# A change to a kernel

A Trainium2 kernel in raw Bass for eight cores. Each change is traced through the code before it is run; then its result is given, and at the end why.

## The inputs

From the reference program:

~~~python
kernel_name = 'mk_seq_postln_d1_jaxref_2048_223c92'
~~~

The reference program's inputs, by name, type and shape, before any split over the cores:

~~~text
L0_attn_x: float32 [4, 4096, 2048]
L0_attn_W_Q: float32 [2048, 1536]
L0_attn_W_K: float32 [2048, 1536]
L0_attn_W_V: float32 [2048, 1536]
L0_attn_W_O: float32 [1536, 2048]
L0_attn_FK0: float32 [1792, 32]
L0_attn_PK0: float32 [4, 8, 64]
L0_attn_FV0: float32 [1792, 32]
L0_attn_PV0: float32 [4, 8, 64]
L0_attn_FK1: float32 [1024, 64]
L0_attn_PK1: float32 [8, 8, 64]
L0_attn_FV1: float32 [1024, 64]
L0_attn_PV1: float32 [8, 8, 64]
L0_ffn_w_gate: float32 [2048, 8192]
L0_ffn_w_up: float32 [2048, 8192]
L0_ffn_w_down: float32 [8192, 2048]
~~~

## The kernel

This version passes the check below. Parts that the changes do not touch are left out, as marked.

~~~python
import numpy as np
import ml_dtypes
from collections import deque
from contextlib import ExitStack
import concourse.bass as bass
import concourse.mybir as mybir
from concourse.bass_utils import run_bass_kernel_spmd
F32 = mybir.dt.float32
BF16 = mybir.dt.bfloat16
U16 = mybir.dt.uint16
AF = mybir.ActivationFunctionType
ALU = mybir.AluOpType
D = 2048
T = 4096
NCK = 16
HPN = 12
FF = 8192
EPS = 1e-5
ORDER_A = (6, 7, 4, 5, 2, 3, 0, 1)
GA = []
for b_, L_ in enumerate(ORDER_A):
    if L_ % 2 == 0:
        GA += [(b_, "Q", i) for i in range(6)]
    GA += [(b_, "c", i) for i in range(2)] + [(b_, "K", i) for i in range(6)]
    GA += [(b_, "V", i) for i in range(8)]
NA = len(GA)
GA_OF = {g: n for n, g in enumerate(GA)}
UNITS = [(s, hp) for hp in range(6) for s in range(4)]
UNITS += [(s, hp) for hp in range(6, 12) for s in range(2)] + [(s, hp) for s in (2, 3) for hp in range(6, 12)]
UNIT_OF = {w: u for u, w in enumerate(UNITS)}
NU = len(UNITS)
FIRST = [0]
for s_, _ in UNITS:
    FIRST.append(FIRST[-1] + 8 * s_ + 5)
NSTEP = FIRST[-1]
STEP_UNIT = [u for u in range(NU) for _ in range(FIRST[u + 1] - FIRST[u])]
NTASK = 24
def task_of(u):
    return UNITS[u][1] if u < 36 else u - 24
def last_unit(a):
    return 4 * a + 3 if a < 6 else (2 * a + 13 if a < 12 else a + 24)
def pieces(n):
    s = UNITS[STEP_UNIT[n]][0]
    j = n - FIRST[STEP_UNIT[n]]
    if j < 8 * s:
        return ((j, 0, 512, 0),)
    own, oth = 8 * s, 8 * s + 4
    return (((own, 0, 512, 0),), ((oth, 0, 512, 0),),
            ((own + 1, 128, 384, 0), (own + 3, 384, 128, 384)),
            ((oth + 1, 128, 384, 0), (oth + 3, 384, 128, 384)),
            ((own + 2, 256, 256, 0), (oth + 2, 256, 256, 256)))[j - 8 * s]
def diagonal(n):
    d = n - FIRST[STEP_UNIT[n] + 1] + 5
    return d if d >= 0 else None
MASKED = []
for n_ in range(NSTEP):
    MASKED.append((MASKED[-1] if n_ else 0) + (diagonal(n_) is not None))
def wo_in(fm):
    return 2 if fm < 2 else (6 if fm < 8 else HPN)
WO_OFF = [0, 2048, 4096, 5888, 7680, 9472] + [11264 + 1024 * i for i in range(6)]
def wo_col(ho, fm):
    return WO_OFF[ho] + 128 * fm - (0 if ho < 2 else (256 if ho < 6 else 1024))
def n_atoms(item):
    return {"Q": 16, "K": 16, "V": 16, "wo": 0, "sum": 16, "ssq": 16}[item[0]] + (
        wo_in(item[2]) if item[0] == "wo" else 0)
LEAD = 100.0
def schedule(rate1=3.1, rate2=2.45, bonus=7.0):
    out, items = [], []
    base = deque()
    for tt in range(8):
        if tt % 2 == 0:
            base.extend(("Q", tt, i) for i in range(6))
        base.extend(("K", tt, i) for i in range(6))
        base.extend(("V", tt, i) for i in range(8))
    norms = deque()
    rows = deque()
    apps = deque()
    later = deque()
    resid = {}
    done = set()
    cur = [None, 0]
    now = [0]
    obq = deque(range(4))
    def emit(*w):
        out.append(w)
    def try_obload():
        while obq:
            s = obq[0]
            last = UNIT_OF[(s, 11)] if s < 3 else UNIT_OF[(3, 10)]
            if ("norm", last) not in done or ("V", 7, 7) not in done or (s == 3 and ("wo", 1, 15) not in done):
                return
            obq.popleft()
            emit("obload", s)
            later.append((now[0] + 24, s))
    def finished(it):
        done.add(it)
        kind = it[0]
        if it == ("Q", 6, 5):
            emit("woload", 0)
        if kind in "QKV" and it[2] == (7 if kind == "V" else 5):
            emit("store", kind, it[1])
        if it[:1] + it[2:] == ("V", 7):
            tt = it[1]
            if tt < 6:
                emit("xload", tt + 2)
            if tt == 6:
                emit("woload", 1)
            if tt == 7:
                emit("xres", 0)
                emit("xres", 1)
        if kind == "ssq":
            emit("rstd", it[1])
            if it[1] < 3:
                apps.append((now[0] + 2, "mr", it[1]))
                apps.extend((now[0] + 3 + 2 * fm, "app", it[1], fm) for fm in range(16))
            else:
                emit("mr", it[1])
        try_obload()
    def output(force=False):
        while later and (force or later[0][0] <= now[0]):
            s = later[0][1]
            if s >= 2 and (s not in resid or not (force or resid[s] + 24 <= now[0])):
                return
            later.popleft()
            base.extend(("wo", s, fm) for fm in range(16 if s < 3 else 8))
            if s < 3:
                base.extend((("sum", s), ("ssq", s)))
    def start():
        if base:
            cur[0] = base.popleft()
        else:
            return False
        cur[1] = 0
        items.append(cur[0])
        if cur[0][0] == "sum":
            for fm in range(4):
                emit("sq", cur[0][1], fm)
        return True
    def pump(q):
        while q > 0:
            if cur[0] is None and not start():
                return 0.0
            it = cur[0]
            emit("atom", len(items) - 1, cur[1])
            q -= 0.5 if it[0] == "V" and it[2] % 2 else 1.0
            if it[0] == "ssq" and cur[1] < 12:
                emit("sq", it[1], cur[1] + 4)
            cur[1] += 1
            if cur[1] == n_atoms(it):
                emit("evict", len(items) - 1)
                cur[0] = None
                finished(it)
        return q
    def until(what):
        while what not in done:
            pump(1.0)
    def late(force=False):
        while apps and (force or apps[0][0] <= now[0]):
            w = apps.popleft()
            emit(*w[1:])
            if w[1:] == ("app", 0, 15):
                emit("xres", 2)
                resid[2] = now[0]
            if w[1:] == ("app", 1, 15):
                emit("xres", 3)
                resid[3] = now[0]
            if w[1:] == ("app", 2, 15):
                emit("x1store", 2)
    def row(force=False):
        while rows and (force or rows[0][0] <= now[0]):
            u = rows.popleft()[1]
            emit("rows", u)
            emit("rstore", u)
            norms.append((now[0] + 10, u))
    def norm(force=False):
        while norms and (force or norms[0][0] <= now[0]):
            u = norms.popleft()[1]
            emit("norm", u)
            done.add(("norm", u))
            if u != NU - 1:
                emit("ostore", u)
            try_obload()
    def load(a):
        if a >= 6:
            until(("V", 2 * UNITS[last_unit(a)][0] + 1, 7))
        emit("load", a)
    def values(m):
        u = STEP_UNIT[m]
        if m == FIRST[u] and u > 0:
            pump(bonus)
        emit("av", m)
        if m == FIRST[u + 1] - 1:
            if u >= 3:
                while ("norm", u - 3) not in done:
                    row(True)
                    norm(True)
            emit("fo", u)
            rows.append((now[0] + 1, u))
            a = task_of(u)
            if last_unit(a) == u and a + 2 < NTASK:
                load(a + 2)
    load(0)
    load(1)
    pump(LEAD)
    credit = 0.0
    def mask(m):
        if diagonal(m) is not None:
            emit("mask", m)
    for n in range(0, NSTEP, 2):
        now[0] = n
        for m in (n, n + 1):
            emit("sc", m)
            emit("exp", m)
        if n:
            mask(n - 2)
            mask(n - 1)
        row()
        norm()
        late()
        output()
        rate = rate1 if ("V", 7, 7) not in done else rate2
        credit = pump(credit + 2 * rate)
        if n:
            values(n - 2)
            values(n - 1)
    late(True)
    mask(NSTEP - 2)
    mask(NSTEP - 1)
    values(NSTEP - 2)
    values(NSTEP - 1)
    while ("wo", 3, 7) not in done:
        now[0] += 1
        row()
        norm()
        output(True)
        pump(8.0)
        late(True)
    row(True)
    norm(True)
    base.extend(("wo", 3, fm) for fm in range(8, 16))
    base.extend((("sum", 3), ("ssq", 3)))
    until(("ssq", 3))
    return out, items
SCHED, ITEMS = schedule()
ITEM_OF = {it: i for i, it in enumerate(ITEMS)}
def build_program():
    nc = bass.Bass("TRN2", target_bir_lowering=False)
    st = ExitStack()
    E = st.enter_context
    dt = nc.dram_tensor
    xb = dt("xb", [8, 4, 128, 2048], F32, kind="ExternalInput").ap()
    w1q = dt("w1q", [128, 4608], F32, kind="ExternalInput").ap()
    w1k = dt("w1k", [128, 4608], F32, kind="ExternalInput").ap()
    w1v = dt("w1v", [128, 4608], F32, kind="ExternalInput").ap()
    w2q = dt("w2q", [6, 128, 2048], F32, kind="ExternalInput").ap()
    w2k = dt("w2k", [6, 128, 2048], F32, kind="ExternalInput").ap()
    w2v = dt("w2v", [6, 128, 2048], F32, kind="ExternalInput").ap()
    wf = dt("wf", [128, 1920], F32, kind="ExternalInput").ap()
    pb0 = dt("pb0", [64, 256], F32, kind="ExternalInput").ap()
    pb1 = dt("pb1", [128, 512], F32, kind="ExternalInput").ap()
    wo = dt("wo", [17, 128, 1024], F32, kind="ExternalInput").ap()
    wg = dt("wg", [64, 128, NCK * 128], F32, kind="ExternalInput").ap()
    wu = dt("wu", [64, 128, NCK * 128], F32, kind="ExternalInput").ap()
    wd = dt("wd", [16, 4, 128, 2048], F32, kind="ExternalInput").ap()
    msk = dt("msk", [128, 1536], BF16, kind="ExternalInput").ap()
    eyes = dt("eyes", [128, 256], BF16, kind="ExternalInput").ap()
    outT = dt("outT", [D, 2048], F32, kind="ExternalOutput").ap()
    kspill = dt("kspill", [HPN, 128, T], BF16, kind="Internal").ap()
    vspill = dt("vspill", [HPN, 128, 32 * 130], BF16, kind="Internal").ap()
    qspill = dt("qspill", [HPN, 128, 2048], BF16, kind="Internal").ap()
    ospill = dt("ospill", [4, HPN, 128, 512], BF16, kind="Internal").ap()
    rspill = dt("rspill", [NU, 1024], BF16, kind="Internal").ap()
    x1spill = dt("x1spill", [128, 16384], BF16, kind="Internal").ap()
    NCOL = 106208
    ar = E(nc.sbuf_tensor("ar", [128, NCOL], BF16))
    def A(off, cols, r0=0, rows=128):
        return ar[r0:r0 + rows, off:off + cols]
    w2v_o, w2k_o, w2q_o = 0, 12288, 24576
    xblk_o, st_o, ST = 36864, 53248, 10304
    psk_o, psv_o, psq_o = 73856, 80000, 86240
    e_o, fo_o, osp_o, sm_o, bc_o, msk_o = 89312, 94432, 97504, 99552, 101600, 104672
    w1q_o, w1k_o, w1v_o = st_o, st_o + 4608, st_o + 9216
    wf_o, pb0_o, pb1_o, cb_o = st_o + 13824, st_o + 15744, st_o + 16000, st_o + 16512
    wo_o, mom_o, sq_o, tmp1_o = 24576, 41984, 86240, 88288
    PSQ = (psq_o, e_o)
    OB = (0, 73856, 80000, 73856)
    XR = (45056, 16384)
    RC = 16384
    REG = (0, 16384, 32768, 63488, 79872)
    wring_o, NW = 53248, 5
    ab_o, s_o, mn_o = 49152, 96256, 98304
    sm32 = A(sm_o, 2048, rows=1).bitcast(F32)
    mean1 = E(nc.sbuf_tensor("mean1", [128, 128], BF16))
    eye = A(msk_o, 256)
    ps = E(nc.psum_tensor("ps", [128, 4096], F32))
    def bank(b, rows=128, cols=512, coff=0, r0=0):
        return ps[r0:r0 + rows, 512 * b + coff: 512 * b + coff + cols]
    def banks(b, n):
        return ps[:, b * 512:(b + n) * 512]
    S = lambda n: E(nc.semaphore(n))
    d_wq0, d_wq1, d_wf, d_wk, d_wv = S("d_wq0"), S("d_wq1"), S("d_wf"), S("d_wk"), S("d_wv")
    d_eye, d_wt2, d_mk, d_wo = S("d_eye"), [S("d_wt2%d" % i) for i in range(3)], S("d_mk"), S("d_wo")
    d_xp = [S("d_xp%d" % i) for i in range(3)]
    d_xb = [S("d_xb0"), S("d_xb1")]
    d_ks, d_vs, d_qs = [S("d_ks0"), S("d_ks1")], [S("d_vs0"), S("d_vs1")], [S("d_qs0"), S("d_qs1")]
    d_st = [S("d_st0"), S("d_st1")]
    d_os = [S("d_os%d" % i) for i in range(4)]
    d_rs, d_rl = [S("d_rs0"), S("d_rs1")], [S("d_rl%d" % i) for i in range(3)]
    d_ob, d_xr = [S("d_ob%d" % i) for i in range(4)], [S("d_xr0"), S("d_xr1")]
    d_w = [S("d_w%d" % i) for i in range(NW)]
    d_x1s = S("d_x1s")
    d_x1 = [S("d_x1%d" % i) for i in range(4)]
    d_so = [S("d_so0"), S("d_so1")]
    d_sl = [S("d_sl%d" % i) for i in range(4)]
    s_init, s_pg, s_ev = S("s_init"), S("s_pg"), S("s_ev")
    s_sc, s_exp, s_msk, s_av = S("s_sc"), S("s_exp"), S("s_msk"), S("s_av")
    s_fo, s_ln, s_rec, s_nm = S("s_fo"), S("s_ln"), S("s_rec"), S("s_nm")
    s_sq, s_ssq, s_mm, s_rs, s_t1, s_app = S("s_sq"), S("s_ssq"), S("s_mm"), S("s_rs"), S("s_t1"), S("s_app")
    s_dv, s_pc, s_si, s_h, s_hs = S("s_dv"), S("s_pc"), S("s_si"), S("s_h"), S("s_hs")
    s_r2, s_q2, s_st2, s_mom, s_ml = S("s_r2"), S("s_q2"), S("s_st2"), S("s_mom"), S("s_ml")
    s_t2, s_ap2, s_hl, s_xm = S("s_t2"), S("s_ap2"), S("s_hl"), S("s_xm")
    def f32(off, n):
        return A(off, 2 * n).bitcast(F32)
    def xblk(par):
        return A(xblk_o + par * 8192, 8192)
    def eslot(n):
        return A(e_o + (n % 5) * 1024, 1024)
    def fo(u):
        return A(fo_o + (u % 3) * 1024, 1024, rows=65)
    def rowb(u):
        return A(sm_o + (u % 2) * 1024, 1024, r0=32, rows=1)
    def bcast(u):
        return A(bc_o + (u % 3) * 1024, 1024, rows=64)
    def kslot(a, kt, hd):
        return A(st_o + (a % 2) * ST + kt * 128, 128, r0=64 * hd, rows=64)
    def vslot(a, kt, hd):
        return A(st_o + (a % 2) * ST + 4096 + kt * 130 + 65 * hd, 65)
    def qslot(u, hd):
        a = task_of(u)
        return A(st_o + (a % 2) * ST + 8256 + (512 * UNITS[u][0] if a < 12 else 0), 512, r0=64 * hd, rows=64)
    def psv(slot):
        return A(psv_o + slot * 3120, 3120)
    def c_buf(b, i):
        return A(cb_o + (b % 2) * 1024 + 512 * i, 512, rows=64 if i == 0 else 128)
    def xres(s, fm):
        return A(XR[s % 2] + fm * 512, 512)
    def sqs(s, fm):
        return A(sq_o + (fm % 4) * 512, 512)
    def ev_item(it):
        return NA + ITEM_OF[it] + 1
    def o_count(k, upto):
        return sum(1 for u in range(upto + 1) if u % 4 == k)
    def w1(base, i, kc):
        return A(base + kc * 256 + i * 128, 128) if i < 2 else A(base + 512 + kc * 512 + (i - 2) * 128, 128)
    def pe_first(t):
        for n, (b, kind, i) in enumerate(GA):
            L = ORDER_A[b]
            x_ = xblk(b % 2)
            g = bank(n % 8)
            def xc(kc, c0=0, w=512):
                return x_[:, kc * 512 + c0: kc * 512 + c0 + w]
            if b > 0 and (n == 0 or GA[n - 1][0] != b):
                t.wait_ge(d_xb[b % 2], 16 * ((b + 1) // 2 if b % 2 else b // 2))
            if n >= 8:
                t.wait_ge(s_ev, n - 7)
            if kind == "Q":
                if b == 0 and i == 0:
                    t.wait_ge(d_xp[0], 16)
                    t.wait_ge(d_wq0, 16)
                if b == 0 and i == 2:
                    t.wait_ge(d_xp[1], 32)
                    t.wait_ge(d_wq1, 16)
                nk = 2 if i < 2 else 8
                for kc in range(nk):
                    mm = t.matmul(g, w1(w1q_o, i, kc), xc(kc), start=(kc == 0), stop=(kc == nk - 1))
            elif kind == "c":
                if b == 0 and i == 0:
                    t.wait_ge(d_xp[2], 16)
                    t.wait_ge(d_wf, 48)
                lo, w, off = ((2, 64, wf_o), (8, 128, wf_o + 14 * 64))[i]
                for kc in range(lo, 16):
                    mm = t.matmul(bank(n % 8, rows=w), A(off + (kc - lo) * w, w), xc(kc),
                                  start=(kc == lo), stop=(kc == 15))
            elif kind == "K":
                if b == 0 and i == 0:
                    t.wait_ge(d_wk, 16)
                nk = 2 if i < 2 else 8
                for kc in range(nk - 1):
                    t.matmul(g, w1(w1k_o, i, kc), xc(kc), start=(kc == 0), stop=False)
                if i < 2:
                    t.wait_ge(s_ev, GA_OF[(b, "c", 0)] + 1)
                    t.matmul(g, A(pb0_o + i * 128, 128, rows=32), c_buf(b, 0)[0:32, :], start=False, stop=False)
                else:
                    t.wait_ge(s_ev, GA_OF[(b, "c", 1)] + 1)
                    t.matmul(g, A(pb1_o + (i - 2) * 128, 128, rows=64), c_buf(b, 1)[0:64, :],
                             start=False, stop=False)
                mm = t.matmul(g, w1(w1k_o, i, nk - 1), xc(nk - 1), start=False, stop=True)
            else:
                if b == 0 and i == 0:
                    t.wait_ge(d_wv, 16)
                ts, half = divmod(i, 2)
                nk, w = (2, 256) if half == 0 else (8, 512)
                off = w1v_o + 512 * half
                g = bank(n % 8, cols=w)
                for kc in range(nk - 1):
                    t.matmul(g, xc(kc, ts * 128, 128), A(off + kc * w, w), start=(kc == 0), stop=False)
                if half == 0:
                    t.matmul(g, c_buf(b, 0)[32:64, ts * 128:(ts + 1) * 128], A(pb0_o, 256, r0=32, rows=32),
                             start=False, stop=False, tile_position=(32, 0))
                else:
                    t.matmul(g, c_buf(b, 1)[64:128, ts * 128:(ts + 1) * 128], A(pb1_o, 512, r0=64, rows=64),
                             start=False, stop=False, tile_position=(64, 0))
                mm = t.matmul(g, xc(nk - 1, ts * 128, 128), A(off + (nk - 1) * w, w), start=False, stop=True)
            mm.then_inc(s_pg, 1)
    def values_out(slot, ts, h0, nh):
        return psv(slot).rearrange("p (h t j x) -> p h t j x", h=6, t=4, j=2)[:, h0:h0 + nh, ts, :, 0:64]
    def values_in(b, nh):
        return bank(b, cols=128 * nh).rearrange("p (h j x) -> p h j x", h=nh, j=2)
    def dve_first(v):
# ... lines 420 to 422 left out
        for n, (b, kind, i) in enumerate(GA):
# ... lines 424 to 428 left out
            elif kind == "c":
                ev = v.tensor_copy(c_buf(b, i), bank(n % 8, rows=64 if i == 0 else 128))
            elif kind == "K":
                if i == 0 and b >= 2:
# ... lines 433 to 440 left out
    def store_k(sy, slot, L, h0):
        sy.dma_start(out=kspill[h0:h0 + 6, :, L * 512:(L + 1) * 512].rearrange("h p x -> p h x"),
                     in_=A(psk_o + slot * 3072, 3072).rearrange("p (h x) -> p h x", h=6)).then_inc(d_ks[slot], 16)
    def store_v(sy, slot, L, h0):
        sy.dma_start(out=vspill[h0:h0 + 6, :, L * 520:(L + 1) * 520].rearrange("h p x -> p h x"),
                     in_=psv(slot).rearrange("p (h x) -> p h x", h=6)).then_inc(d_vs[slot], 16)
    def store_q(sy, slot, s, h0):
        sy.dma_start(out=qspill[h0:h0 + 6, :, s * 512:(s + 1) * 512].rearrange("h p x -> p h x"),
                     in_=A(PSQ[slot], 3072).rearrange("p (h x) -> p h x", h=6)).then_inc(d_qs[slot], 16)
    def sp_first(sy):
        sy.dma_start(out=A(msk_o, 1536), in_=msk).then_inc(d_mk, 16)
        for b, L in enumerate(ORDER_A):
            if L % 2 == 0:
                sy.wait_ge(s_ev, GA_OF[(b, "Q", 5)] + 1)
                store_q(sy, b // 2 % 2, L // 2, 0)
            sy.wait_ge(s_ev, GA_OF[(b, "K", 5)] + 1)
            store_k(sy, b % 2, L, 0)
            sy.wait_ge(s_ev, GA_OF[(b, "V", 7)] + 1)
            store_v(sy, b % 2, L, 0)
    def pool_first(p):
        def xpart(L, par, g0, g1):
            return p.dma_start(out=xblk(par)[:, g0 * 2048:g1 * 2048].rearrange("p (g n) -> p g n", g=g1 - g0),
                               in_=xb[L, g0:g1].rearrange("g p n -> p g n"))
# ... lines 464 to 469 left out
        p.dma_start(out=A(wf_o, 1920), in_=wf).then_inc(d_wf, 16)
        p.dma_start(out=A(pb0_o, 256, rows=64), in_=pb0).then_inc(d_wf, 16)
        p.dma_start(out=A(pb1_o, 512), in_=pb1).then_inc(d_wf, 16)
        p.dma_start(out=A(w1k_o, 4608), in_=w1k).then_inc(d_wk, 16)
# ... lines 474 to 482 left out
    def pe_attention(t):
        t.wait_ge(s_ev, NA)
        for what, *k in SCHED:
            if what == "sc":
                pe_scores(t, k[0])
            elif what == "av":
                pe_values(t, k[0])
            elif what == "atom":
                pe_atom(t, k[0], k[1])
    def pe_scores(t, n):
# ... lines 493 to 498 left out
        ps_ = pieces(n)
        for pi, (kt, q0, w, c0) in enumerate(ps_):
            for hd in range(2):
                mm = t.matmul(bank(2 * (n % 2) + hd, cols=w, coff=c0), kslot(a, kt, hd),
                              qslot(u, hd)[:, q0:q0 + w], start=True, stop=True, tile_position=(64 * hd, 0))
        mm.then_inc(s_sc, 1)
    def pe_values(t, n):
# ... lines 506 to 511 left out
        ps_ = pieces(n)
        for hd in range(2):
            for pi, (kt, q0, w, c0) in enumerate(ps_):
                mm = t.matmul(bank(6 + hd, rows=65, cols=w, coff=q0), vslot(task_of(u), kt, hd),
                              eslot(n)[:, hd * 512 + c0: hd * 512 + c0 + w], start=(n == FIRST[u]),
                              stop=(n == FIRST[u + 1] - 1 and pi == len(ps_) - 1))
        mm.then_inc(s_av, 1)
    def pe_atom(t, gi, j):
        it = ITEMS[gi]
# ... lines 521 to 560 left out
    def act_attention(a):
        a.wait_ge(d_qs[1], 32)
        for what, *k in SCHED:
            if what == "exp":
# ... lines 565 to 568 left out
                a.activation(eslot(n), banks(2 * (n % 2), 2), AF.Exp, scale=0.125).then_inc(s_exp, 1)
            elif what == "rows":
                u = k[0]
                a.wait_ge(s_fo, u + 1)
                if u > 0:
                    a.wait_ge(s_rec, u)
                a.activation(sm32, A(fo_o + (u % 3) * 1024, 1024, r0=64, rows=1), AF.Ln).then_inc(s_ln, 1)
                a.wait_ge(s_ln, u + 1)
                if u >= 2:
# ... lines 578 to 616 left out
    def dve_norm(v, u):
        if u == NU - 1:
            o = OB[3] + 11 * 512
        else:
            o = osp_o + (u % 4) * 512
            if u >= 4:
                v.wait_ge(d_os[u % 4], 16 * (u // 4))
        v.wait_ge(d_rl[u % 3], 16 * (u // 3 + 1))
        v.tensor_tensor(A(o, 512, rows=64), fo(u)[0:64, 0:512], bcast(u)[:, 0:512], ALU.mult)
        v.tensor_tensor(A(o, 512, r0=64, rows=64), fo(u)[0:64, 512:1024], bcast(u)[:, 512:1024],
                        ALU.mult).then_inc(s_nm, 1)
    def dve_mask(v, n):
        d = diagonal(n)
        kind = (0, 1, 0, 1, 2)[d]
        es = eslot(n).rearrange("p (h c x) -> p h c x", h=2, c=4)
        mk = A(msk_o + kind * 512, 512).rearrange("p (h c x) -> p h c x", h=2, c=2)
        v.wait_ge(s_exp, n + 1)
        if d < 2:
            es, mk = es[:, :, 0, :], mk[:, :, 0, :]
        elif d < 4:
            es = es[:, :, 0:4:3, :]
        else:
            es = es[:, :, 0:4:2, :]
        v.tensor_tensor(es, es, mk, ALU.mult).then_inc(s_msk, 1)
    def dve_evict(v, gi):
        it = ITEMS[gi]
        kind, b = it[0], 4 + gi % 2
        v.wait_ge(s_pg, NA + gi + 1)
        if kind == "Q":
            if it[2] == 0:
                v.wait_ge(d_qs[0], 16 * (2 + it[1] // 2))
            ev = v.tensor_copy(A(psq_o + it[2] * 512, 512), bank(b))
        elif kind == "K":
            if it[2] == 0:
                v.wait_ge(d_ks[it[1] % 2], 16 * (4 + it[1] // 2))
            ev = v.tensor_copy(A(psk_o + (it[1] % 2) * 3072 + it[2] * 512, 512), bank(b))
        elif kind == "V":
            if it[2] == 0:
                v.wait_ge(d_vs[it[1] % 2], 16 * (4 + it[1] // 2))
            h0, nh = (0, 4) if it[2] % 2 == 0 else (4, 2)
            ev = v.tensor_copy(values_out(it[1] % 2, it[2] // 2, h0, nh), values_in(b, nh))
        elif kind == "wo":
            _, s, fm = it
            if fm == 0:
                v.wait_ge(d_xr[s % 2], 16 * (s // 2 + 1))
            ev = v.tensor_tensor(xres(s, fm), bank(b), xres(s, fm), ALU.add)
        elif kind == "sum":
            s = it[1]
            if s > 0:
                v.wait_ge(s_app, 16 * s)
            v.tensor_copy(f32(mom_o, 512), bank(b)).then_inc(s_ev, 1)
            v.wait_ge(s_ev, ev_item(it))
            v.tensor_tensor(f32(mom_o + 1024, 512), f32(mom_o, 512), f32(mom_o, 512), ALU.mult).then_inc(s_mm, 1)
            return
        else:
            v.wait_ge(s_mm, 2 * it[1] + 1)
            ev = v.scalar_tensor_tensor(f32(mom_o + 1024, 512), bank(b), EPS, f32(mom_o + 1024, 512),
                                        ALU.add, ALU.subtract)
        ev.then_inc(s_ev, 1)
    def dve_app(v, s, fm):
        n = 16 * s + fm
        tmp = f32(tmp1_o, 512)
        if fm == 0:
            v.wait_ge(s_mm, 2 * s + 2)
        if n > 0:
            v.wait_ge(s_app, n)
        v.tensor_tensor(tmp, xres(s, fm), f32(mom_o + 2048, 512), ALU.mult).then_inc(s_t1, 1)
        v.wait_ge(s_t1, n + 1)
        dst = A(REG[0] + fm * 1024 + s * 512, 512) if s < 2 else xres(s, fm)
        v.tensor_tensor(dst, tmp, f32(mom_o, 512), ALU.subtract).then_inc(s_app, 1)
    def store_x1(sy, s):
        sy.wait_ge(s_app, 16 * (s + 1))
        sy.dma_start(out=x1spill.rearrange("p (f t) -> p f t", f=16)[:, :, (s - 2) * 512:(s - 1) * 512],
                     in_=A(XR[s % 2], 8192).rearrange("p (f t) -> p f t", f=16)).then_inc(d_x1s, 16)
    def sp_attention(sy):
        for what, *k in SCHED:
            if what == "store":
                kind, tt = k
                sy.wait_ge(s_ev, ev_item((kind, tt, 7 if kind == "V" else 5)))
                if kind == "Q":
                    store_q(sy, 0, tt // 2, 6)
                elif kind == "K":
                    store_k(sy, tt % 2, tt, 6)
                else:
                    store_v(sy, tt % 2, tt, 6)
            elif what == "load":
                sp_load(sy, k[0])
            elif what == "ostore":
                u = k[0]
                sy.wait_ge(s_nm, u + 1)
                sy.dma_start(out=ospill[UNITS[u][0], UNITS[u][1]], in_=A(osp_o + (u % 4) * 512, 512)
                             ).then_inc(d_os[u % 4], 16)
            elif what == "rstore":
                sp_rows(sy, k[0])
            elif what == "obload":
                sp_obload(sy, k[0])
            elif what == "x1store":
                store_x1(sy, k[0])
    def sp_rows(sy, u):
        sy.wait_ge(s_rec, u + 1)
        sy.dma_start(out=rspill[u:u + 1, :], in_=rowb(u)).then_inc(d_rs[u % 2], 16)
        sy.wait_ge(d_rs[u % 2], 16 * (u // 2 + 1))
        if u >= 3:
            sy.wait_ge(s_nm, u - 2)
        sy.dma_start(out=bcast(u), in_=rspill[u].partition_broadcast(64)).then_inc(d_rl[u % 3], 16)
    def sp_load(sy, a):
        o = st_o + (a % 2) * ST
        if a < 2:
            sy.wait_ge(s_pg, NA)
        else:
            sy.wait_ge(s_av, FIRST[last_unit(a - 2) + 1])
        if a < 6:
            hp, nt, q0, nq = a, 32, 0, 2048
            stores = 4
        else:
            s, hp = UNITS[last_unit(a)]
            nt, q0, nq = 8 * s + 8, 512 * s if s > 1 else 0, 512 if s > 1 else 1024
            stores = 4 + s + 1
        if a % 6 == 0:
            for par in range(2):
                sy.wait_ge(d_ks[par], 16 * stores)
                sy.wait_ge(d_vs[par], 16 * stores)
            sy.wait_ge(d_qs[0], 16 * (stores - 2))
            sy.wait_ge(d_qs[1], 32)
        sy.dma_start(out=A(o, nt * 128), in_=kspill[hp, :, 0:nt * 128]).then_inc(d_st[a % 2], 16)
        sy.dma_start(out=A(o + 8256, nq), in_=qspill[hp, :, q0:q0 + nq]).then_inc(d_st[a % 2], 16)
        sy.dma_start(out=A(o + 4096, nt * 130), in_=vspill[hp, :, 0:nt * 130]).then_inc(d_st[a % 2], 16)
    def sp_obload(sy, s):
        nh = 12 if s < 3 else 11
        last = UNIT_OF[(s, nh - 1)]
        for i in range(4):
            sy.wait_ge(d_os[i], 16 * o_count(i, last))
        if s == 0:
            sy.wait_ge(s_pg, ev_item(("V", 7, 7)))
        elif s == 1:
            for par in range(2):
                sy.wait_ge(d_ks[par], 16 * 8)
        elif s == 2:
            for par in range(2):
                sy.wait_ge(d_vs[par], 16 * 8)
        else:
            sy.wait_ge(s_pg, ev_item(("wo", 1, 15)))
        sy.dma_start(out=A(OB[s], 512 * nh).rearrange("p (h q) -> p h q", h=nh),
                     in_=ospill[s, 0:nh].rearrange("h p q -> p h q")).then_inc(d_ob[s], 16)
    def pool_attention(p):
        for what, *k in SCHED:
            if what == "xload":
                tt = k[0]
                p.wait_ge(s_pg, ev_item(("V", tt - 2, 7)))
                p.dma_start(out=xblk(tt % 2).rearrange("p (g n) -> p g n", g=4),
                            in_=xb[tt].rearrange("g p n -> p g n")).then_inc(d_xb[tt % 2], 16)
            elif what == "woload":
                g0, g1 = ((0, 11), (11, 17))[k[0]]
                p.wait_ge(s_pg, ev_item((("Q", 6, 5), ("V", 6, 7))[k[0]]))
                p.dma_start(out=A(wo_o + 1024 * g0, 1024 * (g1 - g0)).rearrange("p (g n) -> p g n", g=g1 - g0),
                            in_=wo[g0:g1].rearrange("g p n -> p g n")).then_inc(d_wo, 16)
            elif what == "xres":
                s = k[0]
                if s < 2:
                    p.wait_ge(s_pg, ev_item(("V", 7, 7)))
                else:
                    p.wait_ge(s_app, 16 * (s - 1))
                p.dma_start(out=A(XR[s % 2], 8192).rearrange("p (g n) -> p g n", g=4),
                            in_=xb[2 * s].rearrange("g p n -> p g n")).then_inc(d_xr[s % 2], 16)
        p.wait_ge(s_av, FIRST[last_unit(NTASK - 2) + 1])
    def x1f(blk, fm):
        return A(REG[blk] + fm * 1024, 1024)
    def hslot(blk, k):
        region = ((2, 3, 4, 1), (2, 3, 4, 0))[blk][k // 16]
        return A(REG[region] + (k % 16) * 1024, 1024)
    def wslot(p_):
        return A(wring_o + (p_ % NW) * 2048, 2048)
    def sqb(fm):
        return A(ab_o + (fm % 2) * 1024, 1024)
    def quarters(blk, fm):
        return (3, 0, 1, 2) if blk == 0 and fm == 15 else (0, 1, 2, 3)
    def moments(blk):
        base = REG[4] if blk == 0 else s_o
        return [f32(base + 2048 * i, 1024) for i in range(3)]
    def ostage(blk, fm):
        base = REG[4] + 6144 if blk == 0 else ab_o
        return f32(base + 2048 * (fm % 2), 1024)
    def pe_ffn(t):
        for blk in range(2):
# ... lines 801 to 850 left out
    def pe_stats(t, blk, fm):
        t.wait_ge(s_q2, 16 * blk + fm + 1)
        sq = sqb(fm)
        for i, src in enumerate((x1f(blk, fm), sq)):
            for th in range(2):
                mm = t.matmul(bank(4 + 2 * i + th), mean1[:, :], src[:, th * 512:(th + 1) * 512],
                              start=(fm == 0), stop=(fm == 15))
        mm.then_inc(s_st2, 1)
    def act_ffn(a):
        for blk in range(2):
            for k in range(64):
                K, p = 64 * blk + k, 192 * blk + 2 * k
                a.wait_ge(s_pc, p + 1)
                if K >= 2:
                    a.wait_ge(s_h, K - 1)
                a.activation(A(s_o + (k % 2) * 1024, 1024), banks(4 * (k % 2), 2),
                             AF.Silu).then_inc(s_si, 1)
                if blk == 1 and k == 0:
                    act_moments(a, 0)
        act_moments_last(a)
    def act_moments(a, blk):
        m_, v_, r_ = moments(blk)
        a.wait_ge(s_mom, 4 * blk + 3)
        a.activation(r_, v_, AF.Ln).then_inc(s_ml, 1)
        a.wait_ge(s_ml, 2 * blk + 1)
        a.activation(r_, r_, AF.Exp, scale=-0.5).then_inc(s_ml, 1)
    def dve_moments(v, blk):
        m_, v_, r_ = moments(blk)
        v.wait_ge(s_st2, 16 * (blk + 1))
        v.tensor_copy(m_, banks(4, 2)).then_inc(s_mom, 1)
        v.wait_ge(s_mom, 4 * blk + 1)
        v.tensor_tensor(v_, m_, m_, ALU.mult).then_inc(s_mom, 1)
        v.wait_ge(s_mom, 4 * blk + 2)
        v.scalar_tensor_tensor(v_, banks(6, 2), EPS, v_, ALU.add, ALU.subtract).then_inc(s_mom, 1)
        v.wait_ge(s_ml, 2 * blk + 2)
        v.tensor_tensor(m_, m_, r_, ALU.mult).then_inc(s_mom, 1)
        v.wait_ge(s_mom, 4 * blk + 4)
    def olast(fm):
        return f32(REG[4] + 2048 * (fm % 4), 1024)
    def mean_part(i):
        return A(REG[3] + 1024 * i, 1024)
    LASTB = (0, 2, 6, 4)
    def pe_last(t):
        for fm in range(16):
            b = LASTB[fm % 4]
            if fm == 0:
                t.wait_ge(d_eye, 16)
                t.wait_ge(s_hl, 2)
            if fm == 2:
                t.wait_ge(s_mom, 5)
            if fm >= 4:
                t.wait_ge(s_ap2, 16 + fm - 3)
            for th in range(2):
                cols = slice(th * 512, (th + 1) * 512)
                t.matmul(bank(b + th), eye[:, 0:128], x1f(1, fm)[:, cols], start=True, stop=False)
                t.matmul(bank(b + th), eye[:, 128:256], mean_part(0)[:, cols], start=False, stop=False)
                mm = t.matmul(bank(b + th), eye[:, 128:256], mean_part(1)[:, cols], start=False, stop=True)
            mm.then_inc(s_xm, 1)
    def act_moments_last(a):
        m_, v_, r_ = moments(1)
        a.wait_ge(s_st2, 32)
        a.activation(v_, banks(4, 2), AF.Square).then_inc(s_ml, 1)
        a.wait_ge(s_mom, 5)
        a.activation(r_, v_, AF.Ln).then_inc(s_ml, 1)
        a.wait_ge(s_ml, 4)
        a.activation(r_, r_, AF.Exp, scale=-0.5).then_inc(s_ml, 1)
    def dve_last(v):
        m_, v_, r_ = moments(1)
        v.wait_ge(s_ml, 3)
        v.scalar_tensor_tensor(v_, banks(6, 2), EPS, v_, ALU.add, ALU.subtract).then_inc(s_mom, 1)
        v.tensor_copy(mean_part(0), banks(4, 2)).then_inc(s_hl, 1)
        v.wait_ge(s_hl, 1)
        v.tensor_tensor(mean_part(1), banks(4, 2), mean_part(0), ALU.subtract).then_inc(s_hl, 1)
        v.wait_ge(s_ml, 5)
        for fm in range(16):
            if fm >= 4:
                v.wait_ge(d_sl[fm % 4], 16 * (fm // 4))
            v.wait_ge(s_xm, fm + 1)
            v.tensor_tensor(olast(fm), banks(LASTB[fm % 4], 2), r_, ALU.mult).then_inc(s_ap2, 1)
    def dve_apply(v, blk, fm):
        m_, v_, r_ = moments(blk)
        n = 16 * blk + fm
        xf, o = x1f(blk, fm), ostage(blk, fm)
        if n >= 2:
            v.wait_ge(d_so[fm % 2], 16 * (n // 2))
        v.tensor_tensor(o, xf, r_, ALU.mult).then_inc(s_t2, 1)
        v.wait_ge(s_t2, n + 1)
        v.tensor_tensor(o, o, m_, ALU.subtract).then_inc(s_ap2, 1)
    def dve_ffn(v, dv):
        for blk in range(2):
            for k in range(64):
                K, p = 64 * blk + k, 192 * blk + 2 * k
                i = k % 4
                if blk == 1 and k == 0:
                    dve_sums(v, 0, 15)
                if blk == 0 and k < 3:
                    for fm in range(*((0, 8), (8, 12), (12, 16))[k]):
                        dve_app(v, 3, fm)
                if blk == 0 and k == 3:
                    v.wait_ge(s_app, 64)
                    v.wait_ge(d_x1s, 16)
                v.wait_ge(s_si, K + 1)
                v.wait_ge(s_pc, p + 2)
                if blk == 1 and k == 32:
                    v.wait_ge(d_so[0], 128)
                    v.wait_ge(d_so[1], 128)
                if k == 48:
                    v.wait_ge(s_ap2, 16) if blk == 1 else v.wait_ge(d_x1s, 32)
                v.tensor_tensor(hslot(blk, k), banks(4 * (k % 2) + 2, 2), A(s_o + (k % 2) * 1024, 1024),
                                ALU.mult).then_inc(s_h, 1)
                if blk == 1 and k == 0:
                    dve_moments(v, 0)
                if blk == 1 and 2 <= k < 18:
                    dve_apply(v, 0, k - 2)
                if i < 3:
                    continue
                h = [hslot(blk, k - 3 + j) for j in range(4)]
                ab = [A(ab_o + j * 1024, 1024) for j in range(4)]
                m1, m2, n1, n2 = (A(mn_o + j * 1024, 1024) for j in range(4))
                v.wait_ge(s_h, K + 1)
                if K >= 4:
                    v.wait_ge(s_hs, K // 4)
                for j in range(4):
                    v.tensor_scalar(ab[j].bitcast(U16), h[j].bitcast(U16), 0x7fff, None, ALU.bitwise_and).then_inc(s_dv, 1)
                    dv += 1
                v.wait_ge(s_dv, dv)
                for o, x, y, op in ((m1, ab[0], ab[1], ALU.max), (m2, ab[2], ab[3], ALU.max),
                                    (n1, ab[0], ab[1], ALU.min), (n2, ab[2], ab[3], ALU.min)):
                    v.tensor_tensor(o, x, y, op).then_inc(s_dv, 1)
                    dv += 1
                v.wait_ge(s_dv, dv - 2)
                v.tensor_tensor(m1, m1, m2, ALU.min).then_inc(s_dv, 1)
                v.wait_ge(s_dv, dv)
                v.tensor_tensor(n1, n1, n2, ALU.max).then_inc(s_dv, 1)
                dv += 2
                v.wait_ge(s_dv, dv)
                v.tensor_tensor(m1, m1, n1, ALU.max).then_inc(s_dv, 1)
                dv += 1
                v.wait_ge(s_dv, dv)
                for j in range(4):
                    v.tensor_tensor(ab[j], ab[j], m1, ALU.is_ge).then_inc(s_dv, 1)
                    dv += 1
                for j in range(4):
                    v.wait_ge(s_dv, dv - 3 + j)
                    mul = v.tensor_tensor(h[j], ab[j], h[j], ALU.mult)
                mul.then_inc(s_hs, 1)
            for fm in range(16):
                v.wait_ge(s_pc, 192 * blk + 128 + 4 * (fm + 1))
                v.tensor_tensor(x1f(blk, fm), banks(2 * (fm % 2), 2), x1f(blk, fm), ALU.add).then_inc(s_r2, 1)
                if blk == 1 or fm < 15:
                    dve_sums(v, blk, fm)
        dve_last(v)
    def dve_sums(v, blk, fm):
        n = 16 * blk + fm
        v.wait_ge(s_r2, n + 1)
        if n >= 2:
            v.wait_ge(s_st2, n - 1)
        if fm == 0:
            v.wait_ge(s_hs, 16 * (blk + 1))
        v.tensor_tensor(sqb(fm), x1f(blk, fm), x1f(blk, fm), ALU.mult).then_inc(s_q2, 1)
    def sp_ffn(sy):
        store_x1(sy, 3)
        sy.dma_start(out=eye, in_=eyes).then_inc(d_eye, 16)
        sy.wait_ge(d_x1s, 32)
        sy.wait_ge(s_pc, 192 - 3)
        for i in range(4):
            sy.dma_start(out=A(REG[1] + i * 4096, 4096), in_=x1spill[:, i * 4096:(i + 1) * 4096]).then_inc(d_x1[i], 16)
        for fm in range(16):
            sy.wait_ge(s_ap2, fm + 1)
            sy.dma_start(out=outT[fm * 128:(fm + 1) * 128, 0:1024], in_=ostage(0, fm)).then_inc(d_so[fm % 2], 16)
        for fm in range(16):
            sy.wait_ge(s_ap2, 16 + fm + 1)
            sy.dma_start(out=outT[fm * 128:(fm + 1) * 128, 1024:2048], in_=olast(fm)).then_inc(d_sl[fm % 4], 16)
        for i in range(2):
            sy.wait_ge(d_so[i], 16 * 8)
        for i in range(4):
            sy.wait_ge(d_sl[i], 16 * 4)
    def pool_ffn(g):
        for blk in range(2):
            for j in range(192):
                p = 192 * blk + j
                if j < 128:
                    src = (wg, wu)[j % 2][j // 2]
                else:
                    fm, q = divmod(j - 128, 4)
                    src = wd[fm, quarters(blk, fm)[q]]
                if p >= NW:
                    g.wait_ge(s_pc, p - NW + 1)
                g.dma_start(out=wslot(p), in_=src).then_inc(d_w[p % NW], 16)
    with nc.Block() as block:
        @block.tensor
        def _(t):
            pe_first(t)
            pe_attention(t)
            pe_ffn(t)
        @block.vector
        def _(v):
            dve_first(v)
            dve_attention(v)
            dve_ffn(v, 0)
        @block.scalar
        def _(a):
            act_attention(a)
            act_ffn(a)
        @block.sync
        def _(sy):
            sp_first(sy)
            sp_attention(sy)
            sp_ffn(sy)
        @block.gpsimd
        def _(p):
            pool_first(p)
            pool_attention(p)
            pool_ffn(p)
    return nc, st
_PERM = None
def _perm():
    global _PERM
    if _PERM is None:
        p = np.arange(FF)
        _PERM = 4 * (p % 2048) + (p // 2048)
    return _PERM
def _wtiles(w):
    r = w.reshape(NCK, 128, 64, 128).transpose(2, 1, 0, 3).reshape(64, 128, NCK * 128)
    return np.ascontiguousarray(r[_fill()])
def _fill():
    k = np.arange(64)
    return k // 4 + 16 * (k % 4)
def _wdown(w):
    r = w.reshape(64, 128, 16, 128)[_fill()].reshape(4, 16, 128, 16, 128)
    return np.ascontiguousarray(r.transpose(3, 0, 2, 1, 4).reshape(16, 4, 128, 2048))
def _blockdiag(P):
    nh, r, dk = P.shape
    out = np.zeros((nh * r, nh * dk), np.float32)
    for h in range(nh):
        out[h * r:(h + 1) * r, h * dk:(h + 1) * dk] = P[h]
    return out
def _masks(parity):
    tri = (np.arange(128)[:, None] <= np.arange(128)[None, :]).astype(np.float32)
    oth = np.full((128, 128), float(parity), np.float32)
    out = np.zeros((128, 3, 2, 2, 128), np.float32)
    for kind, (m0, m1) in enumerate(((tri, tri), (oth, oth), (tri, oth))):
        out[:, kind, :, 0] = m0[:, None]
        out[:, kind, :, 1] = m1[:, None]
    return out.reshape(128, 1536).astype(ml_dtypes.bfloat16)
def _chunks(w):
    c = w.shape[0] // 128
    return w.reshape(c, 128, -1).transpose(1, 0, 2).reshape(128, -1)
def _tier01(w):
    return np.ascontiguousarray(np.concatenate([_chunks(w[:256, :256]), _chunks(w[:1024, 256:768])], 1))
def _pieces(w, n):
    return np.ascontiguousarray(w.reshape(128, -1, n).transpose(1, 0, 2))
def _tier2(w):
    return _pieces(_chunks(w[:, 768:]), 2048)
def _tiles(parity):
    out = []
    for g in range(4):
        own = [2 * (4 * g + i) + parity for i in range(4)]
        out += own + [2 * (4 * g + i) + 1 - parity for i in range(4)]
    return out
_CACHE = {}
# ... lines 1112 to 1143 left out
def kernel(**inputs):
    in_maps = prep_inputs(**inputs)
    if "nc" not in _CACHE:
        nc, st = build_program()
        _CACHE["nc"] = nc
        _CACHE["st"] = st
    res = run_bass_kernel_spmd(_CACHE["nc"], in_maps, core_ids=list(range(8)))
    return assemble(res.results)
def assemble(results):
    out = np.empty((4, 32, 128, D), np.float32)
    for c in range(8):
        o = np.asarray(results[c]["outT"])
        out[c // 2, c % 2::2] = o.T.reshape(16, 128, D)
    return out.reshape(4, T, D)
~~~

## The check

Each version is built for the chip and then run in the instruction-level simulator with its race detector on. The run must end, and the outputs must be finite and agree with the reference within bounds. A version can fail by a data race, a semaphore race, a deadlock, NaN or inf, wrong values, a read of memory that it has not written, or a refusal by the build. The simulator fills memory that was never written with NaN and refuses most reads of bytes that still belong to an earlier tile. The race detector takes semaphore waits and drains, with what follows from them, as order. Queue order serves between TensorE's matmuls and transposes, except in the row-tile case below; on another engine it does not order a compute instruction's write after an earlier compute instruction's read, whatever the distance. It also counts as data races, when nothing orders them, two engines on one PSUM bank and 32-partition quadrant, reads included; two matmuls from different row tiles of one tiling mode into one bank and quadrant; and two Pool instructions in which different Q7 cores both read or both write the same 16 partitions, the cores being counted from each operand's start partition. A wait on an engine's compute instruction covers its earlier compute instructions. Most reads of SBUF or PSUM bytes last written under another tensor's name are refused, padding included.

## Change 1, to the kernel above

~~~diff
--- before.py
+++ after.py
@@ -26,7 +26,7 @@
 NA = len(GA)
 GA_OF = {g: n for n, g in enumerate(GA)}
 UNITS = [(s, hp) for hp in range(6) for s in range(4)]
-UNITS += [(s, hp) for hp in range(6, 12) for s in range(2)] + [(s, hp) for s in (2, 3) for hp in range(6, 12)]
+UNITS += [(s, hp) for s0 in (0, 2) for hp in range(6, 12) for s in (s0, s0 + 1)]
 UNIT_OF = {w: u for u, w in enumerate(UNITS)}
 NU = len(UNITS)
 FIRST = [0]
@@ -34,11 +34,11 @@
     FIRST.append(FIRST[-1] + 8 * s_ + 5)
 NSTEP = FIRST[-1]
 STEP_UNIT = [u for u in range(NU) for _ in range(FIRST[u + 1] - FIRST[u])]
-NTASK = 24
+NTASK = 18
 def task_of(u):
-    return UNITS[u][1] if u < 36 else u - 24
+    return UNITS[u][1] if u < 24 else 6 + (u - 24) // 2
 def last_unit(a):
-    return 4 * a + 3 if a < 6 else (2 * a + 13 if a < 12 else a + 24)
+    return 4 * a + 3 if a < 6 else 2 * a + 13
 def pieces(n):
     s = UNITS[STEP_UNIT[n]][0]
     j = n - FIRST[STEP_UNIT[n]]
@@ -64,7 +64,7 @@
     return {"Q": 16, "K": 16, "V": 16, "wo": 0, "sum": 16, "ssq": 16}[item[0]] + (
         wo_in(item[2]) if item[0] == "wo" else 0)
 LEAD = 100.0
-def schedule(rate1=3.1, rate2=2.45, bonus=7.0):
+def schedule(rate1=3.7, rate2=1.7, bonus=7.0):
     out, items = [], []
     base = deque()
     for tt in range(8):
@@ -223,20 +223,20 @@
         if n:
             values(n - 2)
             values(n - 1)
-    late(True)
     mask(NSTEP - 2)
     mask(NSTEP - 1)
     values(NSTEP - 2)
     values(NSTEP - 1)
     while ("wo", 3, 7) not in done:
-        now[0] += 1
+        now[0] += 3
         row()
         norm()
+        late()
         output(True)
-        pump(8.0)
-        late(True)
+        pump(16.0)
     row(True)
     norm(True)
+    late(True)
     base.extend(("wo", 3, fm) for fm in range(8, 16))
     base.extend((("sum", 3), ("ssq", 3)))
     until(("ssq", 3))
@@ -337,7 +337,7 @@
         return A(st_o + (a % 2) * ST + 4096 + kt * 130 + 65 * hd, 65)
     def qslot(u, hd):
         a = task_of(u)
-        return A(st_o + (a % 2) * ST + 8256 + (512 * UNITS[u][0] if a < 12 else 0), 512, r0=64 * hd, rows=64)
+        return A(st_o + (a % 2) * ST + 8256 + (512 * UNITS[u][0] if a < 12 else 512 * (UNITS[u][0] - 2)), 512, r0=64 * hd, rows=64)
     def psv(slot):
         return A(psv_o + slot * 3120, 3120)
     def c_buf(b, i):
@@ -730,7 +730,7 @@
             stores = 4
         else:
             s, hp = UNITS[last_unit(a)]
-            nt, q0, nq = 8 * s + 8, 512 * s if s > 1 else 0, 512 if s > 1 else 1024
+            nt, q0, nq = 8 * s + 8, 512 * (s - 1), 1024
             stores = 4 + s + 1
         if a % 6 == 0:
             for par in range(2):
~~~

### Trace

1. Hunks in order.
   - `UNITS`: after u=35 the order is (2,6),(3,6),(2,7),…,(3,11), so FIRST and the unit numbers of s=2,3 change.
   - `NTASK = 18`, `task_of`, `last_unit`: s=2 and s=3 of a head pair share one staging slot.
   - `rate1=3.7, rate2=1.7`: atoms interleave differently with the steps.
   - Tail: the forced `late(True)` goes behind the loop, the loop calls a plain `late()`, steps `now` by 3 and pumps 16.
   - `qslot`: column 512*(s-2) for a≥12.
   - `sp_load`: `q0 = 512 * (s - 1)`, nq = 1024, and `stores` now takes s=3 at a=12.

2. Unit arithmetic. u=24 gives 6+0=6, u=35 gives 11, u=36 gives 12, u=47 gives 17. `last_unit(6)=25`, `last_unit(11)=35`, `last_unit(12)=37`, `last_unit(17)=47`. The first 24 units use 6*68=408 steps, the next 12 use 108 (to 516), the last 12 use 6*50=300 (to 816). All of these agree with `task_of`.

3. Staging bytes. For a≥12, s=3: nt=32, K takes 4096 columns, V 4160 (4096..8256), Q 1024 (8256..9280), under ST=10304. q0=1024 covers s=2 in the first 512 columns and s=3 in the next, matching 512*(s-2). For a=6..11, s=1: q0=0, nq=1024, nt=16, as before. Units with s=2 read key tiles up to 23, all loaded.

4. Are spilled K, V and Q complete before load 12? `a % 6 == 0` fires at a=0, 6, 12. At a=12 stores=8, so d_ks and d_vs wait for 128: four stores per parity from `sp_first` and four from `sp_attention`. d_qs[0] waits for 96: two first-phase stores (b=0 and b=4) plus four later, six in all. The old a=18 wait asked for the same. Loads 13..17 follow on SP behind those satisfied waits. `load(12)` runs `until(("V", 7, 7))`, so the stores precede it in SCHED and SP does not wait on something behind itself.

5. Slot reuse. `sp_load(a)` waits `s_av >= FIRST[last_unit(a - 2) + 1]`; for a=14 that is FIRST[38], the end of both units of task 12. `values` emits it only after that unit's last `av`, which closes the overwrite. The d_st wait lies in the omitted part of `pe_scores`; each task still raises its d_st by 48.

6. Weight ring. `pool_attention` ends with `s_av >= FIRST[last_unit(16) + 1]` = FIRST[46]. Task 16 is even, so slot 0 (53248..63552) is then free; the ring takes 53248..63488. Task 17 lives at 63552 and up. No overlap remains.

7. Does projection work finish in time? Its weight is Q 384 + K 768 + V 768 = 1920. With 100 lead, 3.7 per step and 7 per unit, it ends near step 442. Load 12 is issued at the end of u=33, step 498, so `until` adds nothing there.

8. Output timing. norm 34 and 35 release obload 0 and 1 near steps 514 and 530; their items join 24 steps later. A wo/sum/ssq set is 2*2+6*6+8*12+32=168 atoms. At 1.7 plus about 0.28 per step from bonuses it takes 85 steps: s=0 ends near 623, s=1 near 708. The apps then run two steps apart: app(0,15) near 657, app(1,15) near 742. xres 2 and 3 are therefore emitted before the tail.

9. Can the removed early `late(True)` strand a wait? `sum` of s=2 on DVE waits `s_app >= 32`, which needs every app(1,*) earlier in the DVE queue. Step 8 puts them near 742, and s=2 items cannot enter before obload 2, which now needs norm 46. Unit 46 ends at step 787 and its norm falls near 800; the release time is past 814, so s=2 work starts in the tail. The 60-odd steps of margin cover the estimate.

10. Tail by hand. First trip: now=817, `output(True)` pops s=2 then s=3, since resid[2] and resid[3] exist. Base holds 168 atoms for s=2 and 4+36=40 for wo 3, fm 0..7: 208, thirteen trips of 16. ssq 2 finishes in trip 11 (now=847). mr 2 and app(2,0) come at 850, app(2,1) at 853, and trip 13 finishes ("wo",3,7). `late(True)` then emits the other apps and x1store 2. `sum` of s=3 waits `s_app >= 48`; it is pushed only afterwards, so DVE has those apps ahead of it. The wo 3 evictions of the tail wait on d_xr[1]=32 from xres 3, whose own wait is s_app 32.

11. Last unit. u=47 is (3,11), so `u == NU - 1` still writes head 11 at 73856+5632=79488..80000. That was OB[1]'s head 11; the DVE evict of ("wo",1,15), earlier in the queue, waited s_pg, which covers PE's reads. obload 3 writes only 11*512 columns, ending at 79488. rows 47 leave at 817, norm 47 about 829, before `wo 3` fm≥8 is pushed. The PE wait for it is in omitted `pe_atom`, with s_nm still reaching 48.

12. obload waits. For s=2, last=46: `o_count` counts every stored unit, and ostore 46 is emitted just before `try_obload`. For s=3, last=45, no higher than the counts already met. The order `obq` 2 then 3 holds. OB[2] at 80000..86144 waits d_vs=128 and stays below sq at 86240. OB[3] waits the s_pg of ("wo",1,15).

13. Is psq drained before `sq` writes 86240? Load 12 on SP waits d_qs[0]=96 ahead of obload 0 in the same queue; the wo 0 atoms and their evictions depend on that load, which orders sq after the Q stores. The Trainium skill (DMA page) says the full increment means the data has landed.

14. Output slots and fo. The forced loop `("norm", u - 3) not in done` still guards three fo slots, and `sp_rows` waits s_nm u-2, emitted earlier. d_os per u%4 is unaffected by which head pair a unit holds. PSUM banks 0-3, 4-5 and 6-7 keep their users.

15. Forecast: no fault is found. The riskiest new access is the shared Q/K/V staging of s=2 and s=3 from a=12, closed by `stores = 4 + s + 1` = 8 and the s_av wait of `sp_load`. Next is the tail's deferred apps, closed by `late(True)` ahead of the last `base.extend`. What remains open is the omitted PE waits, so a pass is expected.

Verdict before the run: it passes the check (chance of passing: 88 in 100).

### Result

The version failed with a semaphore race.

~~~text
SemaphoreRace: DVE (I-25564) waits for semaphore $144 d_x1s >= 16, which can be met by SP (I-30854) (incremented it to 16) and also by SP (I-30856) (incremented it to 32): on hardware the wait may pass after either.
~~~

## Trying a fix

DVE's `v.wait_ge(d_x1s, 16)` at block 0, k == 3 in `dve_ffn` guards `ab_o`, which lies on XR[0], against `store_x1(2)`. The message says that store's increment to 16 or a second one, to 32, may satisfy it. The second is `store_x1(3)`, which waits only for `s_app` 64: all apps are done, but neither the first store's completion nor DVE's wait is implied. A DMA's sixteen counts come from several engines, so counts from both stores can mix. The change moved `late(True)` behind the tail's rows, norms and loads, so `x1store` 2 is SP's last scheduled item and no DMA or completion wait separates it from store 3. Previously other SP work followed, which likely supplied the order. The repair can order the second increment after the first; a wait on SP does so without moving the deferred apps.

~~~diff
--- before.py
+++ after.py
@@ -1010,4 +1010,5 @@
         v.tensor_tensor(sqb(fm), x1f(blk, fm), x1f(blk, fm), ALU.mult).then_inc(s_q2, 1)
     def sp_ffn(sy):
+        sy.wait_ge(d_x1s, 16)
         store_x1(sy, 3)
         sy.dma_start(out=eye, in_=eyes).then_inc(d_eye, 16)
~~~

Store 3 is issued only after all 16 counts of store 2, so its increment is ordered after those that DVE's wait counts. The new wait cannot be met by store 3, which follows it on SP. No deadlock is added: store 2 needs only `s_app` 48, and those apps precede the work for s=3 on DVE. The totals 16 and 32 stay. The remaining risk is a second fault in the regrouped tail or in left-out waits that this report hid. Chance of passing: 88 in 100.

The patched version passed the check.

The run confirms the cure: the race report is gone and no second fault showed, though the patched version was not run on a chip. Store 3's increment now follows all 16 counts of store 2, and the tail keeps its deferred apps. The wait gives up any overlap of the two stores and holds SP's later DMAs behind store 2. That earlier SP work supplied the order was marked likely in the try, and no run tested it. Two sentences of the try need correction. Not all work for s=3 follows the apps of s=2 on DVE: the evictions of `wo` 3, fm 0..7, fall in trips 11 to 13, ahead of most of them. Those evictions wait on nothing that store 2 gives, so the new wait still adds no deadlock. And the moved `late(True)` is not what put `x1store` 2 last on SP: the tail emits no load, and its only other SP item is `rstore` 47 at 817, while ssq 2 finishes at 847, so the old forced `late(True)` in each trip would also have come too late.

## Why change 1 failed

For a wait for at least a count, an increment that it does not count but that could fill the count instead is safe only if ordered after the wait or after the increments that it counted. Store 3's was neither, since DVE reaches `s_app` 64 without waiting for store 2.

In the passing kernel, recounting the schedule (not run) puts `x1store` 2 near step 774, ahead of `rstore` 47. Other SP work with its waits then followed, which likely ordered store 2 before store 3 for the check. The Trainium skill's DMA page says that nothing orders DMAs across the 16 engines. The hunk that moved `x1store` 2 behind `rstore` 47 is `UNITS`: unit (2,11) was number 41 and is now 46, so `obload` 2 waits for norm 46 near step 800 and the work for s=2 starts in the tail.

A chip can be harmed: that page says two in-flight DMAs sharing a semaphore can fill a count before the first has finished. The k=3 wait protects `XR[0]` (45056 to 53248) from writes to `ab_o` = 49152, so store 2 could spill overwritten data.

The trace in hindsight. Step 10 reached the place: "`late(True)` then emits the other apps and x1store 2". Of these it checked only that DVE has the apps ahead of the s=3 `sum`. No step looked at `d_x1s`, and step 15 called the deferred apps closed by `late(True)`, which covers DVE order but not SP's store.

Listing SP's DMAs after the loop would have shown it. By steps 10 and 11, `rows` 47 leaves at 817 and `x1store 2` only after the loop, whose last trip is at 853. The next SP instructions are `sy.wait_ge(s_app, 16 * (s + 1))` with s=3 and another `.then_inc(d_x1s, 16)`. The patched version puts `sy.wait_ge(d_x1s, 16)` ahead of both.

The recounted tail numbers hold: 168 + 40 = 208 atoms, thirteen trips, ssq 2 in trip 11. The claim "no fault is found" in step 15 is false, and so is its claim that only the omitted PE waits remain open: the order of SP's two stores was open too, in printed code.

To carry over. When a schedule change moves a DMA on a queue, list which waits used to stand between it and the next DMA that raises the same semaphore, and check for each wait for an intermediate value that every increment it does not count is ordered after the wait or after the increments that it counts.
